# A change to a kernel

A Trainium2 kernel in raw Bass. Each change is traced through the code before it is run; then its result is given, and at the end why.

## The inputs

From the reference program:

~~~python
kernel_name = 'mk_xattn_ffn_d1_seqx_r4_ae4b90'
~~~

The reference program's inputs, by name, type and shape:

~~~text
x: float32 [4, 512, 512]
ctx_512: float32 [4, 512, 128]
L0_xattn_W0: float32 [8, 128, 64]
L0_xattn_a_self0: float32 [8, 64]
L0_xattn_a_neigh0: float32 [8, 64]
L0_xattn_b0: float32 [8, 64]
L0_xattn_W1: float32 [8, 512, 64]
L0_xattn_a_self1: float32 [8, 64]
L0_xattn_a_neigh1: float32 [8, 64]
L0_xattn_b1: float32 [8, 64]
L0_ffn_W1: float32 [2048, 512]
L0_ffn_W2: float32 [512, 2048]
~~~

## The kernel

This version passes the check below. Parts that the changes do not touch are left out, as marked.

~~~python
import concourse.bass as bass
from concourse import mybir
from contextlib import ExitStack
FP32 = mybir.dt.float32
FP16 = mybir.dt.float16
BF16 = mybir.dt.bfloat16
ALU = mybir.AluOpType
ACT = mybir.ActivationFunctionType
AX = mybir.AxisListType
P = 128
G, N, F_IN = 4, 512, 128
H, F_OUT = 8, 64
D = H * F_OUT
FF = 2048
RT = N // P
NT = G * RT
KD = D // P
KF = FF // P
FC = FF // D
HK = KF // 2
LRELU_ALPHA = 0.2
MASK_VAL = -10000000000.0
EPS = 1e-5
QMAX = 127.0
QMIN_SCALE = 1e-5
ROUND16 = 1536.0
class Chain:
    def __init__(self, eng, sem, base=0):
        self.eng, self.sem, self.base, self.n = eng, sem, base, 0
    def __call__(self, ins):
        self.add(ins)
        self.eng.wait_ge(self.sem, self.base + self.n)
    def add(self, ins):
        self.n += 1
        ins.then_inc(self.sem, 1)
def general_attention(nc, A, x2, ident, sb, pb, sem):
# ... lines 37 to 41 left out
    W = [sb("gp_gat_w0", [P, 1, D], FP32), sb("gp_gat_w1", [P, KD, D], FP32)]
# ... lines 43 to 64 left out
    t_dram = nc.dram_tensor("t_scratch", [H, N], FP32)
# ... lines 66 to 69 left out
    const_in, x_in, t_out, t_in = sem("g_const_in"), sem("g_x_in"), sem("g_t_out"), sem("g_t_in")
    chain, v_ready, var_ready, rstd_ready, mask_ready = (sem(s) for s in (
        "g_chain", "g_v_ready", "g_var_ready", "g_rstd_ready", "g_mask_ready"))
# ... lines 73 to 77 left out
    half_set = sem("g_half_set")
    KC = [1, KD]
    TPL = H * RT
    with nc.Block() as block:
        @block.sync
        def _(sp):
# ... lines 84 to 89 left out
            with sp.Fori(0, G) as g:
                sp.wait_ge(x2_ready, 1 + g)
                sp.dma_start(xg[:], x_v[bass.ds(g, 1)].rearrange("o p t d -> (o p) t d")).then_inc(x_in, 16)
                sp.dma_start(ctxT[:, 0, :], A["ctxT"][bass.ds(g, 1)].rearrange("o f n -> (o f) n")).then_inc(x_in, 16)
                for l in range(2):
                    sp.wait_ge(st_ready, 2 * g + l + 1)
# ... lines 96 to 98 left out
        @block.gpsimd
        def _(pool):
            nc.gpsimd.memset(half[:], -0.5).then_inc(half_set, 1)
            pool.wait_ge(half_set, 1)
            with pool.Fori(0, G) as g:
                pool.wait_ge(var_ready, g + 1)
                nc.gpsimd.tensor_tensor(rstd[:], tmp[:], half[:], ALU.pow).then_inc(rstd_ready, 1)
        @block.tensor
        def _(pe):
# ... lines 108 to 110 left out
            with pe.Fori(0, G) as g:
                pe.wait_ge(x_in, 32 * g + 32)
                for l in range(2):
                    XT = ctxT if l == 0 else hT
# ... lines 115 to 142 left out
                    with pe.Fori(0, H) as h:
                        pe.wait_ge(feat_ready, 12 * g + (RT if l == 0 else 3 * RT))
                        for t in range(RT):
                            k = t % 2
# ... lines 147 to 167 left out
        def _(act):
            act.sem_inc(p_ready, 1)
            act.sem_inc(pT_ready, 1)
            with act.Fori(0, G) as g:
                for l in range(2):
# ... lines 173 to 177 left out
                    for t in range(RT):
                        act.wait_ge(feat_mm, base + (0 if l == 0 else 2 * RT) + t + 1)
                        nc.scalar.copy(feat[:, t, :], psA[t % 2][:]).then_inc(feat_ready, 1)
                    with act.Fori(0, H) as h:
# ... lines 182 to 199 left out
        def _(dve):
# ... lines 201 to 215 left out
            with dve.Fori(0, G) as g:
                link = Chain(dve, chain, before + g * per_all)
                dve.wait_ge(x_in, 32 * g + 32)
                for t in range(RT):
                    link.add(nc.vector.bn_stats(st[:, t, :], xg[:, t, :]))
                dve.wait_ge(chain, link.base + link.n)
                link.add(nc.vector.memset(rest[:], 0.0))
                for t in range(RT):
                    link.add(nc.vector.bn_aggr(mv[:, t, :], st[:, t, :]))
                dve.wait_ge(chain, link.base + link.n)
                link(nc.vector.tensor_scalar(tmp[:], mv[:, :, 1], EPS, None, ALU.add))
                dve.sem_inc(var_ready, 1)
# ... lines 228 to 274 left out
def feed_forward(nc, A, x2, wq, wdeq, ident16, sb, pb, sem):
    w1q = wq[0][:].rearrange("p (c f) -> p c f", c=KD)
    w2q = wq[1][:].rearrange("p (c d) -> p c d", c=KF)
# ... lines 278 to 301 left out
    half_set, chain, xvar, xrstd, xq, xdq_ready = (sem(s) for s in (
        "f_half_set", "f_chain", "f_xvar", "f_xrstd", "f_xq", "f_xdq"))
# ... lines 304 to 306 left out
    with nc.Block() as block:
        @block.gpsimd
        def _(pool):
            nc.gpsimd.memset(nhalf[:], -0.5).then_inc(half_set, 1)
            pool.wait_ge(half_set, 1)
            with pool.Fori(0, G) as g:
                pool.wait_ge(xvar, g + 1)
                nc.gpsimd.tensor_tensor(xrs[:], xve[:], nhalf[:], ALU.pow).then_inc(xrstd, 1)
        @block.sync
        def _(sp):
            with sp.Fori(0, NT // 2) as k:
                for j in range(2):
                    sp.wait_ge(outr, 2 * k + j + 1)
                    sp.dma_start(out_v[:, bass.ds(2 * k + j, 1), :], res[:, j:j + 1, :]).then_inc(stored[j], 16)
            for j in range(2):
                sp.wait_ge(stored[j], 16 * (NT // 2))
        @block.tensor
        def _(pe):
            def transpose_x(g2, i2, n, first=False):
                pe.wait_ge(xq, g2 + 1)
                if not first:
                    pe.wait_ge(xqT_ready, n)
                for c in range(KD):
                    last = nc.tensor.transpose(ps_x[:, c * P:(c + 1) * P], q16_t(g2, i2)[:, c * P:(c + 1) * P], ident16[:])
                last.then_inc(xT, 1)
            def q16_t(g2, i2):
                k = g2 % 2 if isinstance(g2, int) else None
                if k is not None:
                    return q16[:, k, i2, :]
                return q16[:, bass.ds(g2 % 2, 1), i2, :].rearrange("p o d -> p (o d)")
            def hidden(n, j, first=False):
                pe.wait_ge(xqT_ready, n + 1)
                for c in range(FC):
                    if not (first and c < 2):
                        pe.wait_ge(silu, FC * n + c - 1)
                    for kc in range(KD):
                        last = nc.tensor.matmul(ps_1[c % 2][:], xqT[:, j, kc, :], w1q[:, kc, c * D:(c + 1) * D],
                                                start=(kc == 0), stop=(kc == KD - 1))
                    last.then_inc(f1, 1)
# ... lines 346 to 388 left out
        def _(act):
            def copy_xT(n, j, first=False):
                act.wait_ge(xT, n + 1)
                if not first:
                    act.wait_ge(f1, FC * (n - 1))
                nc.scalar.activation(xqT[:, j].rearrange("p c n -> p (c n)"), ps_x[:], ACT.Copy,
                                     bias=-ROUND16).then_inc(xqT_ready, 1)
            def silus(n, i, g, j, first=False):
                if i == 0:
                    act.wait_ge(xdq_ready, g + 1)
                if not first:
                    act.wait_ge(hq, n - 1)
                for c in range(FC):
                    act.wait_ge(f1, FC * n + c + 1)
                    nc.scalar.activation(hid[:, j, c * D:(c + 1) * D], ps_1[c % 2][:], ACT.Silu,
                                         scale=xdq[:, i:i + 1]).then_inc(silu, 1)
            def copy_hT(n, j):
                act.wait_ge(hT, 2 * n + 1)
                if not (isinstance(n, int) and n < 2):
                    act.wait_ge(f2, n - 1)
                nc.scalar.activation(hqT[:, j, 0:HK].rearrange("p c n -> p (c n)"), ps_h[0][:], ACT.Copy,
                                     bias=-ROUND16).then_inc(hqT_a, 1)
            copy_xT(0, 0, first=True)
            copy_xT(1, 1, first=True)
# ... lines 413 to 431 left out
        def _(dve):
            def dequant_x():
                nc.vector.tensor_scalar(xdq[:], xan[:], wdeq[:, 0:1], None, ALU.mult).then_inc(xdq_ready, 1)
            PER_X, PER_T = RT * 4 + 1 + 4, 4
            def prepare_x(g, link):
# ... lines 437 to 439 left out
                for t in range(RT):
                    link.add(nc.vector.bn_stats(xst[:, t, :], gx(t)))
                dve.wait_ge(chain, link.base + link.n)
                link.add(nc.vector.memset(rest[:], 0.0))
                for t in range(RT):
                    link.add(nc.vector.bn_aggr(xmv[:, t, :], xst[:, t, :]))
                dve.wait_ge(chain, link.base + link.n)
                for t in range(RT):
                    link.add(nc.vector.tensor_scalar(xc[:, t, :], gx(t), xmv[:, t, 0:1], None, ALU.subtract))
                dve.wait_ge(chain, link.base + link.n)
                for t in range(RT):
                    link.add(nc.vector.tensor_reduce(xam[:, t:t + 1], xc[:, t, :], AX.X, ALU.max,
                                                     apply_absolute_value=True))
                dve.wait_ge(chain, link.base + link.n)
                nc.vector.tensor_scalar(xve[:], xmv[:, :, 1], EPS, None, ALU.add).then_inc(xvar, 1)
                dve.wait_ge(xrstd, g + 1)
# ... lines 456 to 465 left out
                last.then_inc(xq, 1)
            def round_h(n, j, link, first=False):
                dve.wait_ge(silu, FC * (n + 1))
                link(nc.vector.tensor_reduce(ham[:, j, 0:1], hid[:, j, :], AX.X, ALU.max, apply_absolute_value=True))
                link(nc.vector.tensor_scalar(ham[:, j, 1:2], ham[:, j, 0:1], QMIN_SCALE, 1.0 / QMAX, ALU.max, ALU.mult))
                link(nc.vector.reciprocal(ham[:, j, 2:3], ham[:, j, 1:2]))
                link(nc.vector.tensor_scalar(ham[:, j, 3:4], ham[:, j, 1:2], wdeq[:, 1:2], None, ALU.mult))
                if not first:
                    dve.wait_ge(hT, 2 * (n - 1))
                nc.vector.tensor_scalar(h16[:, j, :], hid[:, j, :], ham[:, j, 2:3], ROUND16,
                                        ALU.mult, ALU.add).then_inc(hq, 1)
            def copy_hT(n, j, first=False):
                dve.wait_ge(hT, 2 * n + 2)
                if not first:
                    dve.wait_ge(f2, n - 1)
                nc.vector.tensor_scalar(hqT[:, j, HK:KF].rearrange("p c n -> p (c n)"), ps_h[1][:], -ROUND16, None,
                                        ALU.add).then_inc(hqT_b, 1)
            def result(n, j, first=False):
                dve.wait_ge(f2, n + 1)
                if not first:
                    dve.wait_ge(stored[j], 8 * (n - j))
                xv = x2[:, n, :] if isinstance(n, int) else x2[:, bass.ds(n, 1), :].rearrange("p o d -> p (o d)")
                nc.vector.scalar_tensor_tensor(out=res[:, j, :], in0=ps_2[:], scalar=ham[:, j, 3:4], in1=xv,
                                               op0=ALU.mult, op1=ALU.add).then_inc(outr, 1)
# ... lines 490 to 521 left out
def wait(eng, sem, value):
    if not isinstance(value, int) or value > 0:
        eng.wait_ge(sem, value)
def at(tensor, i):
    if isinstance(i, int):
        return tensor[:, i]
    return tensor[:, bass.ds(i, 1)].rearrange("p o d -> p (o d)")
def one_neighbour(nc, A, wq, wdeq, ident, ident16, verdict, sb, pb, sem):
    NS = 6
    PC = FF
    X = sb("x_all", [P, NT, D], FP32)
    raw = sb("w_raw", [P, NS, PC], FP32)
    slot = [[0, 1, 2, 3], [4, 5, 0, 1]]
    w16 = sb("w_rounded", [P, 2, PC], FP16)
    wsums = sb("w_sums", [P, 2, KD], FP32)
    wsum = sb("w_sum", [P, 2], FP32)
    wscale = sb("w_scale", [P, 2], FP32)
# ... lines 539 to 551 left out
    E = sb("elu_exp", [P, 2, D], FP32)
    hT = sb("hT", [P, KD, N], FP32)
    gb = sb("gat_out", [P, 2, D], FP32)
    junk = sb("squares", [P, D], FP32)
# ... lines 556 to 579 left out
    HA = 4 * H
# ... lines 581 to 583 left out
    NSQ = 11 + HA
# ... lines 585 to 587 left out
    small = sb("small", [1, 16], FP32)
    warm = sb("warm", [1, 2], FP32)
    bnd = sb("bound", [P, 1], FP32)
    rms = sb("rms", [P, NT], FP32)
    far = sb("far", [P, 2, NT], FP32)
    slack = sb("slack", [P, 1], FP32)
    a_rows = raw[0:HA, 4, 0:F_OUT]
    ps_x = pb("ps_x", [P, D], FP16)
    ps_1 = [pb(f"ps_1_{i}", [P, D], FP32) for i in range(2)]
    ps_h = [pb(f"ps_h_{i}", [P, HK * P], FP16) for i in range(2)]
    ps_2 = pb("ps_2", [P, D], FP32)
    ps_g = [pb(f"ps_g{i}", [P, D], FP32) for i in range(2)]
    idx_dram = nc.dram_tensor("idx_scratch", [NT * P, 1], mybir.dt.uint32)
    idx_v = idx_dram.ap().rearrange("(g p t) o -> p g (t o)", g=G, t=RT)
    ctx_rows = A["ctx"].rearrange("g n f -> (g n) f")
    x_v = A["x"].rearrange("g (p t) d -> p g (t d)", t=RT)
    out_v = A["out"].rearrange("g (p t) d -> p g (t d)", t=RT)
    ff_v = [A["ff1"].rearrange("(c p) f -> p c f", p=P), A["ff2"].rearrange("(c p) d -> p c d", p=P)]
    names = ("id_set ones_set sel_set half_set chain summed wtotal scaled rounded clipped wq_done idx_ready "
             "b1_ready yT_mm yT_cp h0_mm e0 h0_done g1_mm e1 g1_done sq_done x2_done xvar xrstd xq xdq_ready "
             "xT xqT_ready f1 silu hq hTt hqT_a hqT_b f2 outr asq_done norm_sq norm_ready n_mm pow_in pow_out "
             "c_ready warmed c_mm v_in v_mm verdict_ready pow2_in pow2_out").split()
    S = {n: sem("s_" + n) for n in names}
    (id_set, ones_set, sel_set, half_set, chain, summed, wtotal, scaled, rounded, clipped, wq_done, idx_ready,
     b1_ready, yT_mm, yT_cp, h0_mm, e0, h0_done, g1_mm, e1, g1_done, sq_done, x2_done, xvar, xrstd, xq, xdq_ready,
     xT, xqT_ready, f1, silu, hq, hTt, hqT_a, hqT_b, f2, outr, asq_done, norm_sq, norm_ready, n_mm, pow_in, pow_out,
     c_ready, warmed, c_mm, v_in, v_mm, verdict_ready, pow2_in, pow2_out) = (S[n] for n in names)
    x_in = [sem(f"s_x_in{g}") for g in range(G)]
    ff_in = [[sem(f"s_ff_in{i}_{c}") for c in range(KD)] for i in range(2)]
    w0_in, w1_in, b_in, ctx_in, row_in = (sem(f"s_{n}") for n in ("w0_in", "w1_in", "b_in", "ctx_in", "row_in"))
    idx_out, cg_in = [sem("s_idx_out0"), sem("s_idx_out")], sem("s_cg_in")
    idx2_in = [sem(f"s_idx2_in{t}") for t in range(RT)]
    stored = [sem(f"s_stored{i}") for i in range(2)]
    def store_places(eng, g):
        eng.dma_start(idx_v[:, g, :], idx[:, g * RT:(g + 1) * RT, :].rearrange("p t o -> p (t o)")).then_inc(idx_out[min(g, 1)], 16)
    def first_banks(g):
        if isinstance(g, int) and g == 0:
            return ps_1[0], [ps_g[1], ps_1[1], ps_g[0], ps_1[0]]
        return ps_g[0], [ps_g[1], ps_g[0], ps_g[1], ps_g[0]]
    with nc.Block() as block:
        @block.sync
        def _(sp):
            def load_x(g):
                sp.dma_start(X[:, g * RT:(g + 1) * RT, :].rearrange("p t d -> p (t d)"), x_v[:, g, :]).then_inc(x_in[g], 16)
            def load_piece(i, c):
                dst, src = raw[:, slot[i][c], :], ff_v[i]
                n = KD if i == 0 else KF
                src = src[:, c * n // KD:(c + 1) * n // KD, :].rearrange("p c f -> p (c f)") if i == 0 else \
                    src[:, c * n // KD:(c + 1) * n // KD, :]
                if i:
                    dst = dst.rearrange("p (c f) -> p c f", f=D)
                sp.dma_start(dst, src).then_inc(ff_in[i][c], 16)
# ... lines 640 to 643 left out
            load_piece(0, 0)
            sp.wait_ge(x_in[0], 16)
            load_piece(0, 1)
            sp.wait_ge(idx_out[0], 16)
# ... lines 648 to 657 left out
            for c in range(2, KD):
                sp.wait_ge(rounded, c - 1)
                sp.wait_ge(ff_in[1][c - 2], 16)
                load_piece(1, c)
# ... lines 662 to 664 left out
            load_x(3)
            sp.wait_ge(rounded, 3)
            sp.dma_start(raw[:, 2, :].rearrange("p (t f) -> p t f", f=F_IN),
                         A["ctx"].rearrange("g (t p) f -> p (g t) f", p=P)).then_inc(ctx_in, 16)
            sp.wait_ge(rounded, KD + 1)
            sp.dma_start(a_rows, A["a_rows"]).then_inc(row_in, 16)
            with sp.Fori(0, G) as g:
# ... lines 672 to 678 left out
        def _(pool):
            for n, i in enumerate((ident, ident16)):
                nc.gpsimd.memset(i[:], 0.0).then_inc(id_set, 1)
                pool.wait_ge(id_set, 2 * n + 1)
                nc.gpsimd.affine_select(out=i[:], in_=i[:], compare_op=ALU.not_equal, fill=1.0, base=0,
                                        pattern=[[-1, P]], channel_multiplier=1).then_inc(id_set, 1)
            nc.gpsimd.memset(nhalf[:], -0.5)
            nc.gpsimd.memset(warm[:], 0.0).then_inc(id_set, 1)
            nc.gpsimd.memset(phalf[:], 0.5).then_inc(half_set, 1)
            pool.wait_ge(half_set, 1)
            def second_places(g):
                if g:
                    pool.wait_ge(idx_ready, RT * (g + 1))
                    store_places(pool, g)
                    pool.wait_ge(idx_out[1], 16 * g)
                else:
                    pool.wait_ge(idx_out[0], 16)
                for t in range(RT):
                    n = RT * g + t
                    nc.gpsimd.indirect_dma_start(
                        out=idx2[:, n, :], out_offset=None, in_=idx_dram.ap(),
                        in_offset=bass.IndirectOffsetOnAxis(ap=idx[:, n, :], axis=0)).then_inc(idx2_in[t], 16)
            def gather(g):
                wait(pool, yT_mm, g)
                for t in range(RT):
                    pool.wait_ge(idx2_in[t], 16 * (g + 1))
                    nc.gpsimd.indirect_dma_start(
                        out=cg[:, t, :], out_offset=None, in_=ctx_rows,
                        in_offset=bass.IndirectOffsetOnAxis(ap=idx2[:, RT * g + t, :], axis=0)).then_inc(cg_in, 16)
            def add_x(n, j):
                pool.wait_ge(g1_done, n + 1)
                x = at(X, n)
                nc.gpsimd.tensor_tensor(x, x, gb[:, j, :], ALU.add).then_inc(x2_done, 1)
            def root(m):
                pool.wait_ge(xvar, m + 1)
                nc.gpsimd.tensor_tensor(xrs[:], xve[:], nhalf[:], ALU.pow).then_inc(xrstd, 1)
            second_places(0)
            gather(0)
            second_places(1)
            gather(1)
            for g in range(G):
                for t in range(RT):
                    if g and t == 2:
                        root(2 * g)
                        if g == 1:
                            second_places(2)
                    add_x(RT * g + t, t % 2)
                    if g == 0 and t == 2:
                        root(0)
                if g == 1:
                    gather(2)
                root(2 * g + 1)
                if g == 1:
                    second_places(3)
                    gather(3)
            pool.wait_ge(sq_done, NT)
            nc.gpsimd.tensor_scalar(rms[:], sumsq[:], 1.0 / N, EPS, ALU.mult, ALU.add).then_inc(pow2_in, 1)
            pool.wait_ge(pow2_in, 1)
            nc.gpsimd.tensor_tensor(rms[:], rms[:], phalf[:, 0:NT], ALU.pow).then_inc(pow2_out, 1)
            pool.wait_ge(pow_in, 1)
            nc.gpsimd.tensor_tensor(rt0[:], sq0[:], phalf[0:1, 0:NSQ], ALU.pow).then_inc(pow_out, 1)
        @block.tensor
        def _(pe):
            def weight_total(i):
                pe.wait_ge(summed, 2 * i + 2)
                nc.tensor.matmul(ps_2[:, i:i + 1], ones[:], wsum[:, i:i + 1], start=True, stop=True).then_inc(wtotal, 1)
            def gat_transpose(g):
                wait(pe, g1_done, RT * g)
                pe.wait_ge(cg_in, 16 * RT * (g + 1))
                for t in range(RT):
                    last = nc.tensor.transpose(first_banks(g)[0][:, t * P:(t + 1) * P], cg[:, t, :], ident[:])
                last.then_inc(yT_mm, 1)
            def gat_first(g, pieces=range(KD)):
                for c in pieces:
                    if c == 0:
                        pe.wait_ge(yT_cp, g + 1)
                    if c >= 2 and not (isinstance(g, int) and g == 0):
                        pe.wait_ge(h0_done, KD * g + c - 1)
                    nc.tensor.matmul(first_banks(g)[1][c][:], w0[:, c * P:(c + 1) * P], yT[:],
                                     start=True, stop=True).then_inc(h0_mm, 1)
            def gat_second(g, tiles):
                for t in tiles:
                    if t == 0:
                        pe.wait_ge(h0_done, KD * (g + 1))
                    if t >= 2:
                        pe.wait_ge(g1_done, RT * g + t - 1)
                    ps = ps_g[(t + 1) % 2]
                    nc.tensor.matmul(ps[:], sel[:], b1p[:], start=True, stop=False)
                    for c in range(KD):
                        last = nc.tensor.matmul(ps[:], hT[:, c, t * P:(t + 1) * P], w1[:, c, :],
                                                start=False, stop=(c == KD - 1))
                    last.then_inc(g1_mm, 1)
            def transpose_x(n, i):
                if i % 2 == 0:
                    pe.wait_ge(xq, n // 2 + 1 if isinstance(n, int) else (n - i) // 2 + i // 2 + 1)
                wait(pe, xqT_ready, n)
                for c in range(KD):
                    last = nc.tensor.transpose(ps_x[:, c * P:(c + 1) * P],
                                               q16[:, i // 2, i % 2, c * P:(c + 1) * P], ident16[:])
                last.then_inc(xT, 1)
            w1q = wq[0][:].rearrange("p (c f) -> p c f", c=KD)
            w2q = wq[1][:].rearrange("p (c d) -> p c d", c=KF)
            def hidden(n, j):
                pe.wait_ge(xqT_ready, n + 1)
                if isinstance(n, int) and n == 0:
                    pe.wait_ge(h0_done, KD)
                for c in range(FC):
                    wait(pe, silu, FC * n + c - 1)
                    for kc in range(KD):
                        last = nc.tensor.matmul(ps_1[c % 2][:], xqT[:, j, kc, :], w1q[:, kc, c * D:(c + 1) * D],
                                                start=(kc == 0), stop=(kc == KD - 1))
                    last.then_inc(f1, 1)
            def transpose_h(n, j):
                pe.wait_ge(hq, n + 1)
                for b, copied in enumerate((hqT_a, hqT_b)):
                    wait(pe, copied, n)
                    for c in range(HK):
                        k = b * HK + c
                        last = nc.tensor.transpose(ps_h[b][:, c * P:(c + 1) * P], h16[:, j, k * P:(k + 1) * P],
                                                   ident16[:])
                    last.then_inc(hTt, 1)
            def project(n, j, part):
                if part == 0:
                    wait(pe, outr, n)
                pe.wait_ge((hqT_a, hqT_b)[part], n + 1)
                for kc in range(part * HK, (part + 1) * HK):
                    last = nc.tensor.matmul(ps_2[:], hqT[:, j, kc, :], w2q[:, kc, :],
                                            start=(kc == 0), stop=(kc == KF - 1))
                if part == 1:
                    last.then_inc(f2, 1)
            def body(g, gat=True, final=False):
                for i in range(RT):
                    n = RT * g + i
                    transpose_h(n, i % 2)
                    if not (final and i == RT - 1):
                        hidden(n + 1, (i + 1) % 2)
                    if gat and i == 0:
                        gat_transpose(g + 1)
                        gat_first(g + 1, (0, 1))
                    if gat and i in (1, 2):
                        gat_second(g + 1, (2 * i - 2, 2 * i - 1))
                    if final and i == 2:
                        spread_bound()
                    project(n, i % 2, 0)
                    if final and i == RT - 1:
                        slack_row()
                    project(n, i % 2, 1)
                    if not (final and i >= 2):
                        transpose_x(n + 2, (i + 2) % RT)
                    if gat and i == 0:
                        gat_first(g + 1, (2, 3))
                    if final and i == 0:
                        norm_sums()
            def norm_sums():
                pe.wait_ge(norm_ready, 1)
                nc.tensor.matmul(ps_g[0][0:1, 0:10], ones[:, 0:1], norms[:, 1:11], start=True, stop=True)
                nc.tensor.transpose(ps_g[1][0:1, 0:P], norms[:, 0:1], ident[:])
                nc.tensor.transpose(ps_g[1][0:1, P:P + HA], asq[:], ident[0:HA, 0:HA]).then_inc(n_mm, 1)
            def spread_bound():
                pe.wait_ge(c_ready, 1)
                nc.tensor.matmul(ps_g[0][:, 16:17], ones[0:1, :], small[0:1, 8:9], start=True, stop=True).then_inc(c_mm, 1)
            def slack_row():
                pe.wait_ge(v_in, 1)
                nc.tensor.transpose(ps_g[1][0:1, 0:P], slack[:], ident[:]).then_inc(v_mm, 1)
            pe.wait_ge(id_set, 4)
            pe.wait_ge(ones_set, 1)
            pe.wait_ge(w0_in, 16)
            gat_transpose(0)
            gat_first(0)
            pe.wait_ge(w1_in, 16)
            pe.wait_ge(sel_set, 1)
            pe.wait_ge(b1_ready, 1)
            gat_second(0, (0,))
            weight_total(0)
            gat_second(0, (1, 2, 3))
            weight_total(1)
            transpose_x(0, 0)
            transpose_x(1, 1)
            pe.wait_ge(wq_done, KD)
            hidden(0, 0)
            pe.wait_ge(scaled, 2)
            body(0)
            with pe.Fori(1, G - 1) as g:
                body(g)
            body(G - 1, gat=False, final=True)
        @block.scalar
        def _(act):
            def sum_piece(i, c):
                act.wait_ge(ff_in[i][c], 16)
                wait(act, asq_done, KD * i + c)
                nc.scalar.activation(hid[:, 1, :], raw[:, slot[i][c], :], ACT.Abs,
                                     accum_out=wsums[:, i, c:c + 1]).then_inc(asq_done, 1)
            def round_piece(i, c):
                n = KD * i + c
                wait(act, wq_done, n - 1)
                nc.scalar.activation(w16[:, c % 2, :], raw[:, slot[i][c], :], ACT.Copy, scale=wscale[:, i:i + 1],
                                     bias=ROUND16).then_inc(rounded, 1)
            def copy_yT(g):
                act.wait_ge(yT_mm, g + 1)
                wait(act, h0_mm, KD * g)
                nc.scalar.copy(yT[:], first_banks(g)[0][:]).then_inc(yT_cp, 1)
            def gat_first(g, pieces=range(KD)):
                for c in pieces:
                    act.wait_ge(h0_mm, KD * g + c + 1)
                    if isinstance(g, int) and g == 0 and c >= 2:
                        act.wait_ge(h0_done, c - 1)
                    nc.scalar.activation(E[:, (c + 1) % 2, :], first_banks(g)[1][c][:], ACT.Exp,
                                         bias=b0T[:, c:c + 1]).then_inc(e0, 1)
            def warm_silu():
                nc.scalar.activation(warm[0:1, 1:2], warm[0:1, 0:1], ACT.Silu).then_inc(warmed, 1)
            def gat_second(g, tiles):
                for t in tiles:
                    act.wait_ge(g1_mm, RT * g + t + 1)
                    nc.scalar.activation(E[:, (t + 1) % 2, :], ps_g[(t + 1) % 2][:], ACT.Exp).then_inc(e1, 1)
            def squares(g, tiles=range(RT)):
                act.wait_ge(x_in[g], 16)
                for t in tiles:
                    n = RT * g + t
                    wait(act, sq_done, n)
                    nc.scalar.activation(junk[:], X[:, n, :], ACT.Square,
                                         accum_out=sumsq[:, n:n + 1]).then_inc(sq_done, 1)
            def copy_xT(n, j):
                act.wait_ge(xT, n + 1)
                wait(act, f1, FC * (n - 1))
                nc.scalar.activation(xqT[:, j].rearrange("p c n -> p (c n)"), ps_x[:], ACT.Copy,
                                     bias=-ROUND16).then_inc(xqT_ready, 1)
            def silus(n, i):
                if i % 2 == 0:
                    act.wait_ge(xdq_ready, (n - i) // 2 + i // 2 + 1)
                wait(act, hq, n - 1)
                for c in range(FC):
                    act.wait_ge(f1, FC * n + c + 1)
                    nc.scalar.activation(hid[:, i % 2, c * D:(c + 1) * D], ps_1[c % 2][:], ACT.Silu,
                                         scale=xdq[:, i // 2, i % 2:i % 2 + 1]).then_inc(silu, 1)
            def copy_hT(n, j):
                act.wait_ge(hTt, 2 * n + 1)
                wait(act, f2, n - 1)
                nc.scalar.activation(hqT[:, j, 0:HK].rearrange("p c n -> p (c n)"), ps_h[0][:], ACT.Copy,
                                     bias=-ROUND16).then_inc(hqT_a, 1)
            def body(g, gat=True, final=False, between=()):
                for i in range(RT):
                    n = RT * g + i
                    copy_hT(n, i % 2)
                    if not (final and i == RT - 1):
                        silus(n + 1, (i + 1) % RT)
                    if i < len(between):
                        between[i]()
                    if gat and i == 0:
                        copy_yT(g + 1)
                        gat_first(g + 1, (0, 1))
                    if gat and i in (1, 2):
                        gat_second(g + 1, (2 * i - 2, 2 * i - 1))
                    if gat and i > 0 and i < 3:
                        act.wait_ge(warmed, 3 * g + i + 1)
                        warm_silu()
                    if not (final and i >= 2):
                        copy_xT(n + 2, i % 2)
                    if gat and i == 0:
                        gat_first(g + 1, (2, 3))
                        act.wait_ge(warmed, 3 * g + i + 1)
                        warm_silu()
            def square(src, total):
                if len(src.shape) == 2:
                    out = junk[0:src.shape[0], 0:src.shape[1]]
                else:
                    out = junk[:, 0:src.shape[1] * src.shape[2]].rearrange("p (a b) -> p a b", b=src.shape[2])
                nc.scalar.activation(out, src, ACT.Square, accum_out=total).then_inc(norm_sq, 1)
            def square_ctx():
                act.wait_ge(ctx_in, 16)
                act.wait_ge(sq_done, 2 * RT)
                for n in range(NT):
                    wait(act, norm_sq, n)
                    square(raw[:, 2, n * F_IN:(n + 1) * F_IN], rown[:, n:n + 1])
            def square_weights():
                act.wait_ge(norm_sq, NT)
                square(w0[:], norms[:, 1:2])
                for h in range(H):
                    act.wait_ge(norm_sq, NT + 1 + h)
                    square(w1[:, :, h * F_OUT:(h + 1) * F_OUT], norms[:, 2 + h:3 + h])
                act.wait_ge(norm_sq, NT + 1 + H)
                square(b0T[:], norms[:, 10:11])
                act.wait_ge(row_in, 16)
                act.wait_ge(norm_sq, NT + 2 + H)
                square(a_rows, asq[:])
            def square_x():
                act.wait_ge(norm_sq, NT + 3 + H)
                squares(2)
                squares(3)
            act.wait_ge(id_set, 5)
            warm_silu()
            squares(0)
            act.wait_ge(idx_ready, RT)
            store_places(act, 0)
            for c in range(KD - 1):
                sum_piece(0, c)
            copy_yT(0)
            act.wait_ge(b_in, 32)
            gat_first(0)
            sum_piece(0, KD - 1)
            gat_second(0, (0,))
            act.wait_ge(scaled, 1)
            round_piece(0, 0)
            round_piece(0, 1)
            gat_second(0, (1,))
            round_piece(0, 2)
            round_piece(0, 3)
            gat_second(0, (2,))
            sum_piece(1, 0)
            sum_piece(1, 1)
            gat_second(0, (3,))
            sum_piece(1, 2)
            sum_piece(1, 3)
            copy_xT(0, 0)
            squares(1)
            copy_xT(1, 1)
            silus(0, 0)
            act.wait_ge(scaled, 2)
            for c in range(KD):
                round_piece(1, c)
            body(0, between=(lambda: None, square_ctx, square_weights, square_x))
            with act.Fori(1, G - 1) as g:
                body(g)
            body(G - 1, gat=False, final=True)
        @block.vector
        def _(dve):
            def index(n):
                link(nc.vector.max(top[:, n, :], X[:, n, :]))
                link(nc.vector.max_index(place[:, n % 2, :], top[:, n, :], X[:, n, :]))
                nc.vector.tensor_scalar(idx[:, n, :], place[:, n % 2, 0:1], float(N - 1), float(n // RT * N),
                                        ALU.min, ALU.add).then_inc(idx_ready, 1)
            def split_b1():
                dve.wait_ge(b_in, 32)
                link(nc.vector.memset(sel[:], 0.0))
                for k in range(3):
                    last = nc.vector.memset(sel[32 * k:32 * k + 1, :], 1.0)
                last.then_inc(sel_set, 1)
                link(nc.vector.tensor_copy(b1h[:, 0, :], b1[:]))
                link(nc.vector.tensor_tensor(b1r[:, 0, :], b1[:], b1h[:, 0, :], ALU.subtract))
                link(nc.vector.tensor_copy(b1h[:, 1, :], b1r[:, 0, :]))
                link(nc.vector.tensor_tensor(b1r[:, 1, :], b1r[:, 0, :], b1h[:, 1, :], ALU.subtract))
                link(nc.vector.tensor_copy(b1p[0:32, :], b1[0:32, :]))
                link(nc.vector.tensor_copy(b1p[32:64, :], b1r[32:64, 0, :]))
                nc.vector.tensor_copy(b1p[64:96, :], b1r[64:96, 1, :]).then_inc(b1_ready, 1)
            def weight_scale(i):
                dve.wait_ge(asq_done, KD * (i + 1))
                nc.vector.tensor_reduce(wsum[:, i:i + 1], wsums[:, i, :], AX.X, ALU.add).then_inc(summed, 2)
                dve.wait_ge(wtotal, i + 1)
                link(nc.vector.tensor_scalar(wdeq[:, i:i + 1], ps_2[:, i:i + 1], 1.0 / (D * FF), QMIN_SCALE,
                                             ALU.mult, ALU.max))
                nc.vector.reciprocal(wscale[:, i:i + 1], wdeq[:, i:i + 1]).then_inc(scaled, 1)
            def clip_piece(i, c):
                dve.wait_ge(rounded, KD * i + c + 1)
                link(nc.vector.tensor_scalar(w16[:, c % 2, :], w16[:, c % 2, :], ROUND16 - 1, ROUND16 + 1,
                                             ALU.max, ALU.min))
                nc.vector.tensor_scalar(wq[i][:, c * PC:(c + 1) * PC], w16[:, c % 2, :], -ROUND16, None,
                                        ALU.add).then_inc(wq_done, 1)
            def gat_first(g):
                for c in range(KD):
                    k = (c + 1) % 2
                    ps = first_banks(g)[1][c]
                    dve.wait_ge(e0, KD * g + c + 1)
                    link(nc.vector.tensor_scalar(E[:, k, :], E[:, k, :], 1.0, -1.0, ALU.min, ALU.add))
                    nc.vector.scalar_tensor_tensor(out=hT[:, c, :], in0=ps[:], scalar=b0T[:, c:c + 1],
                                                   in1=E[:, k, :], op0=ALU.add, op1=ALU.max).then_inc(h0_done, 1)
            def gat_second(g, tiles):
                for t in tiles:
                    n = RT * g + t
                    k = (t + 1) % 2
                    dve.wait_ge(e1, n + 1)
                    link(nc.vector.tensor_scalar(E[:, k, :], E[:, k, :], 1.0, -1.0, ALU.min, ALU.add))
                    wait(dve, x2_done, n - 1)
                    nc.vector.tensor_tensor(gb[:, t % 2, :], ps_g[k][:], E[:, k, :], ALU.max).then_inc(g1_done, 1)
            def statistics(g, q):
                dve.wait_ge(x2_done, RT * g + 2 * q + 2)
                for t in range(2):
                    link.add(nc.vector.bn_stats(xst[:, t, :], at(X, RT * g + 2 * q + t)))
                dve.wait_ge(chain, link.base + link.n)
                link.add(nc.vector.memset(rest[:], 0.0))
                for t in range(2):
                    link.add(nc.vector.bn_aggr(xmv[:, t, :], xst[:, t, :]))
                dve.wait_ge(chain, link.base + link.n)
                nc.vector.tensor_scalar(xve[:], xmv[:, :, 1], EPS, None, ALU.add).then_inc(xvar, 1)
                for t in range(2):
                    link.add(nc.vector.tensor_scalar(xc[:, t, :], at(X, RT * g + 2 * q + t), xmv[:, t, 0:1], None,
                                                     ALU.subtract))
                dve.wait_ge(chain, link.base + link.n)
                link(nc.vector.tensor_reduce(xam[:], xc[:], AX.X, ALU.max, apply_absolute_value=True))
            def round_x(g, q):
                dve.wait_ge(xrstd, 2 * g + q + 1)
                link(nc.vector.tensor_tensor(xan[:], xam[:], xrs[:], ALU.mult))
                link(nc.vector.tensor_scalar(xan[:], xan[:], QMIN_SCALE, 1.0 / QMAX, ALU.max, ALU.mult))
                link(nc.vector.reciprocal(xiv[:], xan[:]))
                link(nc.vector.tensor_tensor(xA[:], xiv[:], xrs[:], ALU.mult))
                wait(dve, silu, FC * (RT * (g - 1) + 2 * q + 2))
                nc.vector.tensor_scalar(xdq[:, q, :], xan[:], wdeq[:, 0:1], None, ALU.mult).then_inc(xdq_ready, 1)
                for t in range(2):
                    last = nc.vector.tensor_scalar(q16[:, q, t, :], xc[:, t, :], xA[:, t:t + 1], ROUND16,
                                                   ALU.mult, ALU.add)
                last.then_inc(xq, 1)
            def round_h(n, j):
                for c in range(FC):
                    dve.wait_ge(silu, FC * n + c + 1)
                    link.add(nc.vector.tensor_reduce(hmx[:, c:c + 1], hid[:, j, c * D:(c + 1) * D], AX.X, ALU.max,
                                                     apply_absolute_value=True))
                dve.wait_ge(chain, link.base + link.n)
                link(nc.vector.tensor_reduce(ham[:, j, 0:1], hmx[:], AX.X, ALU.max))
                link(nc.vector.tensor_scalar(ham[:, j, 1:2], ham[:, j, 0:1], QMIN_SCALE, 1.0 / QMAX, ALU.max, ALU.mult))
                link(nc.vector.reciprocal(ham[:, j, 2:3], ham[:, j, 1:2]))
                wait(dve, hTt, 2 * (n - 1))
                nc.vector.tensor_scalar(h16[:, j, :], hid[:, j, :], ham[:, j, 2:3], ROUND16,
                                        ALU.mult, ALU.add).then_inc(hq, 1)
            def copy_hT(n, j):
                dve.wait_ge(hTt, 2 * n + 2)
                wait(dve, f2, n - 1)
                nc.vector.tensor_scalar(hqT[:, j, HK:KF].rearrange("p c n -> p (c n)"), ps_h[1][:], -ROUND16, None,
                                        ALU.add).then_inc(hqT_b, 1)
            def result(n, j):
                link(nc.vector.tensor_scalar(ham[:, j, 3:4], ham[:, j, 1:2], wdeq[:, 1:2], None, ALU.mult))
                dve.wait_ge(f2, n + 1)
                wait(dve, stored[j], 8 * (n - j))
                nc.vector.scalar_tensor_tensor(out=res[:, j, :], in0=ps_2[:], scalar=ham[:, j, 3:4], in1=at(X, n),
                                               op0=ALU.mult, op1=ALU.add).then_inc(outr, 1)
            def body(g, gat=True, final=False, between=()):
                for i in range(RT):
                    n = RT * g + i
                    if not (isinstance(n, int) and n == 0):
                        result(n - 1, (i - 1) % 2)
                    copy_hT(n, i % 2)
                    if not (final and i == RT - 1):
                        round_h(n + 1, (i + 1) % 2)
                    if gat and i == 0:
                        gat_first(g + 1)
                    if gat and i in (1, 2):
                        gat_second(g + 1, (2 * i - 2, 2 * i - 1))
                    if gat and i in (1, 3):
                        statistics(g + 1, i // 2)
                        round_x(g + 1, i // 2)
                    if i < len(between):
                        between[i]()
            def norm_rows():
                dve.wait_ge(norm_sq, NT + 3 + H)
                nc.vector.tensor_reduce(norms[:, 0:1], rown[:], AX.X, ALU.max).then_inc(norm_ready, 1)
            def squared_norms():
                dve.wait_ge(n_mm, 1)
                link.add(nc.vector.tensor_reduce(sq0[:, 0:1], ps_g[1][0:1, 0:P], AX.X, ALU.max))
                link.add(nc.vector.tensor_copy(sq0[:, 1:2], ps_g[0][0:1, 9:10]))
                link.add(nc.vector.tensor_copy(sq0[:, 2:10], ps_g[0][0:1, 1:9]))
                link.add(nc.vector.tensor_copy(sq0[:, 10:11], ps_g[0][0:1, 0:1]))
                link(nc.vector.tensor_copy(sq0[:, 11:NSQ], ps_g[1][0:1, P:P + HA]))
                dve.sem_inc(pow_in, 1)
# ... lines 1129 to 1141 left out
            def row_slack():
                dve.wait_ge(c_mm, 1)
                dve.wait_ge(pow2_out, 1)
                link(nc.vector.tensor_scalar(bnd[:], ps_g[0][:, 16:17], 2.0 ** -18, None, ALU.add))
                link(nc.vector.tensor_scalar(far[:, 0, :], top[:, :, 0], -1.0, None, ALU.mult))
                link(nc.vector.tensor_tensor(far[:, 0, :], far[:, 0, :], top[:, :, 0], ALU.max))
                link(nc.vector.tensor_scalar(far[:, 0, :], far[:, 0, :], 2.0 ** -19, None, ALU.mult))
                link(nc.vector.scalar_tensor_tensor(out=far[:, 0, :], in0=rms[:], scalar=bnd[:], in1=far[:, 0, :],
                                                    op0=ALU.mult, op1=ALU.add))
                link(nc.vector.tensor_tensor(far[:, 1, :], top[:, :, 0], top[:, :, 1], ALU.subtract))
                link(nc.vector.tensor_tensor(far[:, 1, :], far[:, 1, :], far[:, 0, :], ALU.subtract))
                nc.vector.tensor_reduce(slack[:], far[:, 1, :], AX.X, ALU.min).then_inc(v_in, 1)
            link = Chain(dve, chain)
            link.add(nc.vector.memset(ones[:], 1.0))
            dve.wait_ge(chain, link.n)
            dve.sem_inc(ones_set, 1)
            dve.wait_ge(x_in[0], 16)
            for t in range(RT):
                index(t)
            split_b1()
            dve.wait_ge(x_in[1], 16)
            for t in range(RT):
                index(RT + t)
            dve.wait_ge(w0_in, 16)
            gat_first(0)
            weight_scale(0)
            gat_second(0, (0,))
            clip_piece(0, 0)
            clip_piece(0, 1)
            gat_second(0, (1,))
            clip_piece(0, 2)
            clip_piece(0, 3)
            gat_second(0, (2,))
            statistics(0, 0)
            gat_second(0, (3,))
            round_x(0, 0)
            statistics(0, 1)
            weight_scale(1)
            round_x(0, 1)
            round_h(0, 0)
            for c in range(KD):
                clip_piece(1, c)
            dve.wait_ge(x_in[2], 16)
            def index_rest(n):
                index(n)
                if n == 2 * RT + 2:
                    dve.wait_ge(x_in[3], 16)
                index(n + 1)
            body(0, between=[lambda t=t: index_rest(2 * (RT + t)) for t in range(RT)])
            norm_rows()
            base = link.n
            per_g = RT * (FC + 4) + KD + RT + 2 * (2 + 1 + 2 + 2 + 1) + 2 * 4
            with dve.Fori(1, G - 1) as g:
                link = Chain(dve, chain, base + (g - 1) * per_g)
                body(g)
                assert link.n == per_g, (link.n, per_g)
            link = Chain(dve, chain, base + (G - 2) * per_g)
            body(G - 1, gat=False, final=True, between=(squared_norms, bound, row_slack))
            dve.wait_ge(v_mm, 1)
            link(nc.vector.tensor_reduce(small[:, 9:10], ps_g[1][0:1, 0:P], AX.X, ALU.min))
            nc.vector.tensor_scalar(verdict[:], small[:, 9:10], 0.0, None, ALU.is_gt).then_inc(verdict_ready, 1)
            result(NT - 1, (NT - 1) % 2)
            dve.wait_ge(verdict_ready, 1)
def attention_and_feed_forward(nc, A):
    with ExitStack() as ctx:
        def scope(c):
            return (lambda n, s, d: c.enter_context(nc.sbuf_tensor(n, s, d)),
                    lambda n, s, d: c.enter_context(nc.psum_tensor(n, s, d)),
                    lambda n: c.enter_context(nc.semaphore(n)))
# ... lines 1211 to 1225 left out
def kernel(**inputs):
# ... lines 1227 to 1246 left out
    ap = {k: nc.dram_tensor(f"in_{k}", v.shape, mybir.dt.from_np(v.dtype), kind="ExternalInput").ap()
          for k, v in arrays.items()}
    out = nc.dram_tensor("out_0", (G, N, D), FP32, kind="ExternalOutput").ap()
    A = dict(ap, out=out, a=[[ap["as0"], ap["an0"]], [ap["as1"], ap["an1"]]], b=[ap["b0"], ap["b1"]])
# ... lines 1251 to 1254 left out
~~~

## The check

Each version is built for the chip and then run in the instruction-level simulator with its race detector on. The run must end, and the outputs must be finite and agree with the reference within bounds. A version can fail by a data race, a semaphore race, a deadlock, NaN or inf, wrong values, a read of memory that it has not written, or a refusal by the build. The simulator fills memory that was never written with NaN and refuses most reads of bytes that still belong to an earlier tile.

## Change 1, to the kernel above

~~~diff
--- before.py
+++ after.py
@@ -603,12 +603,12 @@
     x_v = A["x"].rearrange("g (p t) d -> p g (t d)", t=RT)
     out_v = A["out"].rearrange("g (p t) d -> p g (t d)", t=RT)
     ff_v = [A["ff1"].rearrange("(c p) f -> p c f", p=P), A["ff2"].rearrange("(c p) d -> p c d", p=P)]
-    names = ("id_set ones_set sel_set half_set chain summed wtotal scaled rounded clipped wq_done idx_ready "
+    names = ("id_set ones_set sel_set half_set chain summed wtotal scaled rounded pool_rounded wq_done idx_ready "
              "b1_ready yT_mm yT_cp h0_mm e0 h0_done g1_mm e1 g1_done sq_done x2_done xvar xrstd xq xdq_ready "
              "xT xqT_ready f1 silu hq hTt hqT_a hqT_b f2 outr asq_done norm_sq norm_ready n_mm pow_in pow_out "
              "c_ready warmed c_mm v_in v_mm verdict_ready pow2_in pow2_out").split()
     S = {n: sem("s_" + n) for n in names}
-    (id_set, ones_set, sel_set, half_set, chain, summed, wtotal, scaled, rounded, clipped, wq_done, idx_ready,
+    (id_set, ones_set, sel_set, half_set, chain, summed, wtotal, scaled, rounded, pool_rounded, wq_done, idx_ready,
      b1_ready, yT_mm, yT_cp, h0_mm, e0, h0_done, g1_mm, e1, g1_done, sq_done, x2_done, xvar, xrstd, xq, xdq_ready,
      xT, xqT_ready, f1, silu, hq, hTt, hqT_a, hqT_b, f2, outr, asq_done, norm_sq, norm_ready, n_mm, pow_in, pow_out,
      c_ready, warmed, c_mm, v_in, v_mm, verdict_ready, pow2_in, pow2_out) = (S[n] for n in names)
@@ -718,16 +718,22 @@
             gather(1)
             for g in range(G):
                 for t in range(RT):
-                    if g and t == 2:
+                    if t == 2:
                         root(2 * g)
-                        if g == 1:
-                            second_places(2)
                     add_x(RT * g + t, t % 2)
-                    if g == 0 and t == 2:
-                        root(0)
+                if g == 0:
+                    pool.wait_ge(scaled, 2)
+                    for c in (1, 3):
+                        if c == 3:
+                            root(1)
+                        pool.wait_ge(wq_done, KD + c - 1)
+                        nc.gpsimd.tensor_scalar(w16[:, 1, :], raw[:, slot[1][c], :], wscale[:, 1:2], ROUND16,
+                                                ALU.mult, ALU.add).then_inc(pool_rounded, 1)
                 if g == 1:
+                    second_places(2)
                     gather(2)
-                root(2 * g + 1)
+                if g:
+                    root(2 * g + 1)
                 if g == 1:
                     second_places(3)
                     gather(3)
@@ -801,6 +807,8 @@
                 if part == 0:
                     wait(pe, outr, n)
                 pe.wait_ge((hqT_a, hqT_b)[part], n + 1)
+                if isinstance(n, int) and n == 0 and part == 0:
+                    pe.wait_ge(wq_done, 2 * KD)
                 for kc in range(part * HK, (part + 1) * HK):
                     last = nc.tensor.matmul(ps_2[:], hqT[:, j, kc, :], w2q[:, kc, :],
                                             start=(kc == 0), stop=(kc == KF - 1))
@@ -851,9 +859,9 @@
             gat_second(0, (0,))
             weight_total(0)
             gat_second(0, (1, 2, 3))
-            weight_total(1)
             transpose_x(0, 0)
             transpose_x(1, 1)
+            weight_total(1)
             pe.wait_ge(wq_done, KD)
             hidden(0, 0)
             pe.wait_ge(scaled, 2)
@@ -974,7 +982,8 @@
             copy_yT(0)
             act.wait_ge(b_in, 32)
             gat_first(0)
-            sum_piece(0, KD - 1)
+            for n in range(KD - 1, KD + 2):
+                sum_piece(n // KD, n % KD)
             gat_second(0, (0,))
             act.wait_ge(scaled, 1)
             round_piece(0, 0)
@@ -983,18 +992,16 @@
             round_piece(0, 2)
             round_piece(0, 3)
             gat_second(0, (2,))
-            sum_piece(1, 0)
-            sum_piece(1, 1)
+            sum_piece(1, 2)
             gat_second(0, (3,))
-            sum_piece(1, 2)
             sum_piece(1, 3)
             copy_xT(0, 0)
-            squares(1)
             copy_xT(1, 1)
             silus(0, 0)
             act.wait_ge(scaled, 2)
-            for c in range(KD):
-                round_piece(1, c)
+            round_piece(1, 0)
+            round_piece(1, 2)
+            squares(1)
             body(0, between=(lambda: None, square_ctx, square_weights, square_x))
             with act.Fori(1, G - 1) as g:
                 body(g)
@@ -1019,15 +1026,19 @@
                 link(nc.vector.tensor_copy(b1p[0:32, :], b1[0:32, :]))
                 link(nc.vector.tensor_copy(b1p[32:64, :], b1r[32:64, 0, :]))
                 nc.vector.tensor_copy(b1p[64:96, :], b1r[64:96, 1, :]).then_inc(b1_ready, 1)
-            def weight_scale(i):
+            def weight_sum(i):
                 dve.wait_ge(asq_done, KD * (i + 1))
                 nc.vector.tensor_reduce(wsum[:, i:i + 1], wsums[:, i, :], AX.X, ALU.add).then_inc(summed, 2)
+            def weight_scale(i):
                 dve.wait_ge(wtotal, i + 1)
                 link(nc.vector.tensor_scalar(wdeq[:, i:i + 1], ps_2[:, i:i + 1], 1.0 / (D * FF), QMIN_SCALE,
                                              ALU.mult, ALU.max))
                 nc.vector.reciprocal(wscale[:, i:i + 1], wdeq[:, i:i + 1]).then_inc(scaled, 1)
             def clip_piece(i, c):
-                dve.wait_ge(rounded, KD * i + c + 1)
+                if i and c % 2:
+                    dve.wait_ge(pool_rounded, c // 2 + 1)
+                else:
+                    dve.wait_ge(rounded, KD + c // 2 + 1 if i else c + 1)
                 link(nc.vector.tensor_scalar(w16[:, c % 2, :], w16[:, c % 2, :], ROUND16 - 1, ROUND16 + 1,
                                              ALU.max, ALU.min))
                 nc.vector.tensor_scalar(wq[i][:, c * PC:(c + 1) * PC], w16[:, c % 2, :], -ROUND16, None,
@@ -1106,6 +1117,8 @@
                     copy_hT(n, i % 2)
                     if not (final and i == RT - 1):
                         round_h(n + 1, (i + 1) % 2)
+                    if isinstance(n, int) and n == 0:
+                        round_x(0, 1)
                     if gat and i == 0:
                         gat_first(g + 1)
                     if gat and i in (1, 2):
@@ -1164,30 +1177,31 @@
                 index(RT + t)
             dve.wait_ge(w0_in, 16)
             gat_first(0)
+            weight_sum(0)
             weight_scale(0)
             gat_second(0, (0,))
             clip_piece(0, 0)
             clip_piece(0, 1)
             gat_second(0, (1,))
             clip_piece(0, 2)
+            statistics(0, 0)
+            gat_second(0, (2,))
             clip_piece(0, 3)
-            gat_second(0, (2,))
-            statistics(0, 0)
+            round_x(0, 0)
+            weight_sum(1)
             gat_second(0, (3,))
-            round_x(0, 0)
+            weight_scale(1)
             statistics(0, 1)
-            weight_scale(1)
-            round_x(0, 1)
             round_h(0, 0)
             for c in range(KD):
                 clip_piece(1, c)
             dve.wait_ge(x_in[2], 16)
-            def index_rest(n):
-                index(n)
-                if n == 2 * RT + 2:
-                    dve.wait_ge(x_in[3], 16)
-                index(n + 1)
-            body(0, between=[lambda t=t: index_rest(2 * (RT + t)) for t in range(RT)])
+            def index_rest(i):
+                for n in ((8,), (9, 10), (11, 12, 13), (14, 15))[i]:
+                    if n == 3 * RT:
+                        dve.wait_ge(x_in[3], 16)
+                    index(n)
+            body(0, between=[lambda i=i: index_rest(i) for i in range(RT)])
             norm_rows()
             base = link.n
             per_g = RT * (FC + 4) + KD + RT + 2 * (2 + 1 + 2 + 2 + 1) + 2 * 4
~~~

### Trace

1. Hunks in order.
   - Names: `clipped` becomes `pool_rounded`.
   - Pool loop: `root(0)` now precedes `add_x(2)`. Pool rounds pieces (1,1) and (1,3) from raw slots 5 and 1 into `w16[:, 1]`. `root(1)` sits between them, and `second_places(2)` moves after `add_x(7)`.
   - PE: `project(0, ., 0)` waits `wq_done` 8, and `weight_total(1)` follows two x transposes (`ps_2`, `ps_x`).
   - ACT: `sum_piece(1,0)` and `(1,1)` come earlier, `(1,2)` moves ahead of `gat_second(0, (3,))`, only pieces (1,0) and (1,2) are rounded, and `squares(1)` comes later.
   - DVE: `weight_scale` is split, `clip_piece` has new thresholds, `round_x(0,1)` moves into `body(0)`, the prologue is reordered, and `index_rest` is regrouped as 1, 2, 3, 2 tiles.

2. Names. Both the string and the unpacking tuple carry `pool_rounded` in the same place. No printed line still uses `clipped`. Lines 640-643, 648-657, 662-664, 672-678 and 1129-1141 are not shown.

3. Sums on ACT. The order is (0,3), (1,0), (1,1), then (1,2) and (1,3). Each waits `asq_done` at 3, 4, 5, 6, 7, so the shared output `hid[:, 1]` is serial. Could early (1,2) block? Its load needs `rounded` 1 and `ff_in[1][0]`, and (1,3) needs `rounded` 2. `round_piece(0,0..3)` precedes both sums. The loads of (1,0) and (1,1) lie in unseen lines, but their slots 4 and 5 are free from the start. `weight_sum(0)` waits `asq_done` 4 and reads only `wsums[:, 0]`, disjoint from the columns of piece set 1.

4. `ps_2`. `weight_sum(1)` raises `summed` to 4 only after DVE has passed `weight_scale(0)`, whose `link` waited for the read of column 0. PE waits `summed` 4 before writing column 1, so the engines never meet in that bank. DVE reads column 1 after `wtotal` 2, and PE waits `scaled` 2 before `body(0)` projects into `ps_2`. The bank is safe.

5. Prologue progress.
   - DVE runs tile 0, clips (0,0) and (0,1), tile 1, clip (0,2), then `statistics(0,0)`, which needs `x2_done` 2. Pool does `add_x(0)` and `add_x(1)` before `root(0)`, so `xvar` reaches 1 and `root(0)` runs.
   - Does `root(0)` ahead of `add_x(2)` starve DVE? Tile 2 needs `x2_done` 1 and tile 3 needs 2; both are already met.
   - ACT reaches `sum_piece(1,3)` after `e1` of tile 3. PE tile 3 needs only `g1_done` 2, so `weight_sum(1)` before DVE tile 3 does not close a cycle.
   - PE `transpose_x(0,0)` needs `xq` 1, supplied by `round_x(0,0)` before `weight_sum(1)`. `transpose_x(1,1)` needs `xqT_ready` 1, which ACT supplies after its last sum. Then `wtotal` 2 follows.
   - DVE `statistics(0,1)` needs `x2_done` 4. Pool's `add_x(3)` precedes its `scaled` 2 wait, so that also resolves.

6. The Pool rounding.
   - Inputs: `raw` slots 5 and 1 must be loaded. `scaled` 2 follows `wtotal` 2, `summed` 4 and `asq_done` 8, and ACT's sums waited `ff_in[1][1]` and `ff_in[1][3]`. `wscale[:, 1:2]` is the instruction that increments `scaled`.
   - Reuse: `a_rows` overwrites slot 4 and ctx slot 2, neither read by Pool. `a_rows` waits `rounded` 5, now exactly `round_piece(1,0)`, the reader of slot 4.
   - Operands: all are in SBUF, with an fp32 `[P, 1]` scale and fp16 output, so the ban on Pool and PSUM is not touched. The arithmetic is the same multiply and add of 1536. Separate fp32 roundings instead of ACT's fused one could alter only values lying extremely near a tie.

7. `w16` slots.
   - Slot 0: ACT piece (1,0) has n = 4 and waits `wq_done` 3, so (0,2) is finished. Piece (1,2) has n = 6 and waits 5, so (1,0) is finished.
   - Slot 1: Pool c = 1 waits `wq_done` 4, so (0,3) is finished. Pool c = 3 waits 6, so (1,1) is finished.
   - Clips: c = 0 waits `rounded` 5, c = 1 `pool_rounded` 1, c = 2 `rounded` 6, c = 3 `pool_rounded` 2. Increments total 6 and 2. Each has one producing engine, so no alternative increment meets a wait.

8. Can the clips and Pool deadlock? Clip (1,3) needs Pool past `root(1)`, which needs `xvar` 2. `statistics(0,1)` gives that before `round_h(0,0)`. Pool then needs `wq_done` 6, from clips (1,0) and (1,1). All are earlier on DVE. PE's new wait for 8 comes after `transpose_h(0)` and `hidden(1)`, and DVE finishes the clips without needing those.

9. Moved `round_x(0,1)`. What could overwrite `xc`, `xam` or `xrs` meanwhile? `round_h` writes `hmx`, `ham` and `h16`; `statistics(1,0)` comes at i = 1, later. Pool's `root(2)` needs `xvar` 3, from that later call. `xve` is rewritten by `statistics(0,1)` after `xrstd` 1 was awaited. For progress, `round_h(1,1)` needs `silu` 8, supplied by ACT from `hidden(1)`, which PE issues before `project(0)`. Then `xq` 2 arrives before DVE enters `gat_first(1)`, so PE `transpose_x(2,2)` and ACT `copy_xT(2,0)` proceed. ACT `silus(2,2)` still waits `xdq_ready` 2.

10. Moved `squares(1)`. It must read X tiles 4-7 before Pool adds the attention output there. `add_x(4)` needs `g1_done` 5, hence `e1` 5 from ACT in `body(0)` at i = 1. Before that ACT call, `square_ctx` executes `act.wait_ge(sq_done, 2 * RT)`, value 8. All eight square reads are complete, and `junk` is also ordered.

11. Index regrouping. Tiles 8; 9, 10; 11, 12, 13; 14, 15 cover every tile once. Tile 12 is preceded by `x_in[3]`. Pool `second_places(2)` wants `idx_ready` 12, reached at i = 2. `gather(2)` needs `yT_mm` 2 from PE i = 0. `root(3)` follows and serves `round_x(1,1)` at i = 3. `second_places(3)` comes after `root(3)`, so its need for index 15, behind that `round_x`, is no cycle.

12. Chain counting. `round_x(0,1)` in the body fires only when n is the integer 0, so the Fori body keeps `per_g` = 4·8 + 4 + 4 + 16 + 8 = 64. The terms are RT(FC+4) = 32, KD = 4, RT = 4, two statistics calls of 8 and two round_x calls of 4. `base = link.n` is taken after `body(0)` and absorbs the move.

13. Weighing. No fault was found on printed lines. The riskiest new access is Pool's write of `w16[:, 1, :]` for piece (1,3). It is closed by `pool.wait_ge(wq_done, KD + c - 1)` and by the clip's wait on `pool_rounded`. Residual risk lies in the unseen sync waits and in the Pool operand form. The forecast is a pass.

Verdict before the run: it passes the check (chance of passing: 87 in 100).

### Result

The version passed the check.

## Why change 1 passed

A near version failed with a data race:

~~~text
RaceCondition: Single-core race (core 0)
READ(w2q) without proper synchronization with prior op WRITE(w2q) which is DVE instruction #94, but this READ is only synchronized with DVE instructions through #92.
Prior Instruction I-1967 : DVE TensorScalarPtr wait:S[s_chain]>=59 out=[dt.bfloat16@w2q_set+2048:[[8192, 128], [1, 2048]]] in=[dt.float16@w_rounded_set+2048:[[4096, 128], [1, 2048]], -1536] op0=AluOpType.add reverse0=False op1=AluOpType.bypass reverse1=False apply_transpose=False is_tensor_scalar_addr=False is_scalar_tensor_tensor=False is_tensor_tensor_scan=False negate_second_output=False  update:S[s_wq_done]++1
[cut]
~~~

From that version to this one (the hunks that bear on the fault; 6 others are left out):

~~~diff
--- before.py
+++ after.py
@@ -806,4 +808,6 @@
                     wait(pe, outr, n)
                 pe.wait_ge((hqT_a, hqT_b)[part], n + 1)
+                if isinstance(n, int) and n == 0 and part == 0:
+                    pe.wait_ge(wq_done, 2 * KD)
                 for kc in range(part * HK, (part + 1) * HK):
                     last = nc.tensor.matmul(ps_2[:], hqT[:, j, kc, :], w2q[:, kc, :],
~~~

The easiest place to break was the first read of `w2q`. `project(0, ., 0)` multiplies with `kc` 0 to 7. One piece is 2048 columns, four `kc`, so it reads pieces (1,0) and (1,1), after waiting only for `hqT_a` 1 from ACT.

In the kernel before the change, ACT reached `copy_hT(0, 0)` after `round_piece(1, 3)`, whose `wait(act, wq_done, n - 1)` with n = 7 required 6: both pieces written. The change gives pieces 1 and 3 to Pool. ACT's last rounding is (1,2), n = 6, which requires 5: only (1,0).

The near version had no PE wait; its ACT order is not printed, but its message fits that reduced order. Its message names DVE #94 writing `w2q_set+2048`, which is piece (1,1), with the reader synchronized through #92, likely the final write of (1,0). The added `pe.wait_ge(wq_done, 2 * KD)` requires 8, hence all four pieces. Part 1 was covered anyway: it waits for `hqT_b`, which DVE raises after every clip.

The rule comes from the message and the code: a read of what another engine wrote needs a wait chain reaching the producing write.

On a chip. No chip run of this version is shown, and a pass in the simulator leaves that open.

The trace in hindsight. The trace nevertheless passed over the risk that decides the case. Step 8 tests "PE's new wait for 8" only for a deadlock. No step asks what ordered PE's read of `w2q` after ACT lost `round_piece(1, 3)`, and step 7 derives the value 5 for (1,2) without following it to `project`. Step 13 instead ranks Pool's write of `w16[:, 1, :]` as riskiest. Steps 7 and 12 recount correctly: 6 and 2 increments, 64 links. The pass settles, for the simulator, the Pool operand form and the rounding that steps 6 and 13 left open, and the unseen loads of step 3.

To carry over. When work moves from one engine to another, list the waits the removed instructions carried and check which later readers on a third engine relied on them through a semaphore chain; here the `wq_done` value that ACT's chain guaranteed fell from 6 to 5, while the read still needed 6, and in this version PE waits itself.
